# A change to a kernel

A Trainium2 kernel in raw Bass. Each change is traced through the code before it is run; then its result is given, and at the end why.

## The inputs

The reference program's inputs, by name, type and shape:

~~~text
L0_attn_x: float32 [4, 2048, 256]
L0_attn_in_proj_w: float32 [128, 256]
L0_attn_log_decay: float32 [64]
L0_attn_frequency: float32 [64]
L0_attn_coupling: float32 [4, 16, 16]
L0_attn_out_proj_w: float32 [256, 128]
L0_attn_gate_w: float32 [256, 256]
L0_attn_gate_b: float32 [256]
L0_attn_n1_g: float32 [256]
L0_attn_n1_b: float32 [256]
L0_attn_n2_g: float32 [256]
L0_attn_n2_b: float32 [256]
L0_attn_mlp_w1: float32 [1024, 256]
L0_attn_mlp_b1: float32 [1024]
L0_attn_mlp_w2: float32 [256, 1024]
L0_attn_mlp_b2: float32 [256]
L0_ffn_ln_gamma: float32 [256]
L0_ffn_ln_beta: float32 [256]
L0_ffn_fc1_q: int32 [256, 1024]
L0_ffn_fc1_scales: float32 [2, 1024]
L0_ffn_fc1_bias: float32 [1024]
L0_ffn_fc2_q: int32 [1024, 256]
L0_ffn_fc2_scales: float32 [8, 256]
L0_ffn_fc2_bias: float32 [256]
~~~

## The kernel

This version passes the check below. Parts that the changes do not touch are left out, as marked.

~~~python
from contextlib import ExitStack
import concourse.bass as bass
from concourse import mybir
F32 = mybir.dt.float32
F32R = mybir.dt.float32r
I32 = mybir.dt.int32
ALU = mybir.AluOpType
ACT = mybir.ActivationFunctionType
P = 128
EPS = 1e-5
ROUND_TO_INT = 12582912.0
ROUND_TO_13_BITS = 1536.0
INV_TWO_PI = 0.15915494309189535
TURN = 6.283185
def build(nc, x, in_proj_w, log_decay, frequency, coupling, out_proj_w, gate_w, gate_b, n1_g, n1_b,
          n2_g, n2_b, mlp_w1, mlp_b1, mlp_w2, mlp_b2, ln_gamma, ln_beta, fc1_q, fc1_scales, fc1_bias,
          fc2_q, fc2_scales, fc2_bias, out):
    B, T, D = x.shape
    K2 = in_proj_w.shape[0]
    K = K2 // 2
    H, KH, _ = coupling.shape
    M = mlp_w1.shape[0]
    KT = D // P
    MT = M // P
    PAIRS = MT // 2
    GT = 512
    ST = GT // P
    G = B * T // GT
    GB = T // GT
    SLOTS = 2 * PAIRS
# ... lines 31 to 34 left out
    with ExitStack() as ctx:
        def sb(name, shape, dt=F32):
            return ctx.enter_context(nc.sbuf_tensor(name, shape, dt))
        def sem(name):
            return ctx.enter_context(nc.semaphore(name))
# ... lines 40 to 47 left out
        cos_t = sb("cos_t", [P, T])
        sin_t = sb("sin_t", [P, T])
        decay = sb("decay", [P, GT])
# ... lines 51 to 55 left out
        carry_mask = sb("carry_mask", [P, GB])
# ... lines 57 to 73 left out
        beta_bias = dots[:, 0:1]
# ... lines 75 to 79 left out
        x_in = sb("x_in", [P, 2, ST, D])
        xn = sb("xn", [P, ST, D])
        xT_hi, xT_lo = (sb(f"xT_{h}", [P, KT, GT], F32R) for h in ("hi", "lo"))
        rot = sb("rot", [P, 2, GT])
        scanned = sb("scanned", [P, GT])
        turned_hi, turned_lo = (sb(f"turned_{h}", [P, GT], F32R) for h in ("hi", "lo"))
        gate = sb("gate", [P, ST, D])
        mid = sb("mid", [P, 4, ST * D])
        x1, x1b, x2n = (mid[:, k, :].rearrange("p (t d) -> p t d", d=D) for k in range(3))
        hid = mid[:, 3, :].rearrange("p (m n) -> p m n", n=GT)
        x1T_hi, x1T_lo = (sb(f"x1T_{h}", [P, KT, GT], F32R) for h in ("hi", "lo"))
# ... lines 91 to 93 left out
        yn, zb = (late[:, k, :].rearrange("p (t d) -> p t d", d=D) for k in (1, 3))
        yT_hi, yT_lo = (sb(f"yT_{h}", [P, KT, GT], F32R) for h in ("hi", "lo"))
        carry = sb("carry", [P, 1])
        y_shift = [sb(f"y_shift{k}", [P, ST]) for k in range(2)]
        class Stat:
            def __init__(self, name, double):
# ... lines 100 to 112 left out
                self.done = sem(f"{name}_done")
                self.partsd = sem(f"{name}_partsd")
                self.ratiod = sem(f"{name}_ratiod")
        st_x, st_1, st_2, st_y, st_z = (Stat(n, d) for n, d in
# ... lines 117 to 135 left out
        ps_acc = ctx.enter_context(nc.psum_tensor("ps_acc", [P, ST, D], F32))
        ps_aux = ctx.enter_context(nc.psum_tensor("ps_aux", [P, 2, GT], F32))
# ... lines 138 to 147 left out
        x_loaded = sem("x_loaded")
# ... lines 149 to 169 left out
        up_bias_made = sem("up_bias_made")
        fup_bias_made = sem("fup_bias_made")
        xn_done = sem("xn_done")
        xT_ps = sem("xT_ps")
        xT_hid, xT_lod = sem("xT_hid"), sem("xT_lod")
        beta_ps = sem("beta_ps")
        rot_done = sem("rot_done")
        turned_in = sem("turned_in")
        back_parts = sem("back_parts")
        scan_done = sem("scan_done")
        carry_done = sem("carry_done")
        back_done = sem("back_done")
# ... lines 182 to 191 left out
        x1T_hid, x1T_lod = sem("x1T_hid"), sem("x1T_lod")
# ... lines 193 to 195 left out
        down_done = sem("down_done")
        x2_done = sem("x2_done")
        y_done = sem("y_done")
        yn_done = sem("yn_done")
        yT_ps = sem("yT_ps")
        yT_hid, yT_lod = sem("yT_hid"), sem("yT_lod")
        zb_done = sem("zb_done")
        z_done = sem("z_done")
        z_shift = sem("z_shift")
        y_shift_done = sem("y_shift_done")
        z_scaled = sem("z_scaled")
        out_done = sem("out_done")
        def step(i, s):
            if isinstance(i, int) and (i == 0 or i == G):
                return s if i == 0 else SLOTS * G - 2 * PAIRS + s
            return i * SLOTS + (s - PAIRS)
        def over_rows(vec):
# ... lines 213 to 220 stand in the diff
                return [s for s in range(SLOTS) if (self.mlp if s < PAIRS else self.ffn)]
# ... lines 222 to 228 stand in the diff
        LOOP_FROM, LOOP_TO = 2, G - 2
        def run(eng, iteration):
            for i in range(-1, LOOP_FROM):
                iteration(i, i % 2, stages(i))
            with eng.Fori(0, (LOOP_TO - LOOP_FROM) // 2) as j:
                for u in range(2):
                    iteration(j * 2 + (LOOP_FROM + u), u, Stages())
# ... lines 236 to 239 left out
        def _(sp):
            def load_x(n, par):
                sp.dma_start(x_in[:, par, :, :], x_rows[n]).then_inc(x_loaded, 16)
            def rows(dst, batch, loaded):
                a = 0
                for _, vec, n in batch:
                    if vec.shape[0] == n * P:
                        sp.dma_start(dst[a:a + n, :], vec.rearrange("(k p) -> k p", p=P)).then_inc(loaded, 16)
                    else:
                        for half in range(2):
                            sp.dma_start(dst[a:a + 1, half * K:(half + 1) * K],
# ... lines 251 to 262 left out
            sp.wait_ge(st_x.agg, 1)
# ... lines 264 to 276 left out
            def iteration(i, par, on):
                if on.final:
                    sp.wait_ge(out_done, i - 1)
                    sp.dma_start(out_rows[i - 2], zb).then_inc(stored, 16)
                if on.mlp and on.next_stat:
                    sp.wait_ge(y_done, i + 1)
                    sp.dma_start(x_in[:, par, :, :], x_rows[i + 2]).then_inc(x_loaded, 16)
# ... lines 284 to 286 left out
        def _(pool):
# ... lines 288 to 294 left out
            nc.gpsimd.memset(carry_mask[:, 0:1], 0.0).then_inc(const_made, 1)
            nc.gpsimd.memset(carry_mask[:, 1:GB], 1.0).then_inc(const_made, 1)
# ... lines 297 to 302 left out
            nc.gpsimd.memset(tiny[K:K2, 4:5], TURN).then_inc(const_made, 1)
            pool.wait_ge(const_made, 10)
            def stat(st, n, free):
# ... lines 306 to 317 left out
                nc.gpsimd.tensor_tensor(st.shift[:, :], st.neg[:, :], st.r[:, :], ALU.mult).then_inc(st.done, 1)
                if st.double:
# ... lines 320 to 322 left out
                    nc.gpsimd.tensor_tensor(st.ratio[:, :], st.parts[:, 0, :], st.parts[:, 1, :],
                                            ALU.mult).then_inc(st.ratiod, 1)
# ... lines 325 to 340 left out
            def dequantise(k, w, loaded):
                pool.wait_ge(loaded, 32)
                nc.gpsimd.tensor_scalar(w, w.bitcast(I32), -128.0, 0.0, ALU.add, ALU.add).then_inc(centred, 1)
                pool.wait_ge(centred, k + 1)
                nc.gpsimd.tensor_tensor(w, w, ffn_scale, ALU.mult).then_inc(deq_done, 1)
# ... lines 346 to 348 left out
            def iteration(i, par, on):
                if on.final:
                    def free_z():
                        if not isinstance(i, int) or i > 2:
                            pool.wait_ge(z_scaled, i - 2)
                    stat(st_z, i - 2, free_z)
                    pool.wait_ge(y_shift_done, i - 1)
                    pool.wait_ge(st_z.done, i - 1)
                    nc.gpsimd.tensor_tensor(st_z.neg[:, :], st_z.shift[:, :], y_shift[par][:, :],
                                            ALU.add).then_inc(z_shift, 1)
                    pool.wait_ge(z_scaled, i - 1)
                    nc.gpsimd.tensor_tensor(zb, zb, y[par], ALU.add).then_inc(out_done, 1)
# ... lines 361 to 365 left out
                if on.mlp:
                    def free_2():
                        if not isinstance(i, int) or i > 0:
                            pool.wait_ge(y_done, i)
                    stat(st_2, i, free_2)
                    nc.gpsimd.tensor_tensor(y_shift[par][:, :], st_2.neg[:, :], st_2.r[:, :], ALU.mult).then_inc(
                        y_shift_done, 1)
                    def free_y():
                        if not isinstance(i, int) or i > 0:
                            pool.wait_ge(yn_done, i)
                            pool.wait_ge(zb_done, i)
# ... lines 377 to 379 left out
                if on.front:
                    pool.wait_ge(x1_done, i + 2)
                    if on.mlp:
                        pool.wait_ge(y_done, i + 1)
                    if isinstance(i, int) and i == -1:
                        pool.wait_ge(rest_bc_in, 16 * 3)
                    nc.gpsimd.tensor_tensor(x1b, x1, over_rows(mlp_b2_bc), ALU.add).then_inc(x1b_done, 1)
# ... lines 387 to 392 left out
        def _(pe):
# ... lines 394 to 400 left out
            transpose(ps_acc[:, 0, 0:NEARLY], early_rows[:, :]).then_inc(cols_ps, 1)
# ... lines 402 to 412 left out
            def finish_small_weights():
                pe.wait_ge(coup_made, 1)
                pe.wait_ge(outT_done, 1)
                nc.tensor.matmul(staged(1)[:, GT:GT + D], coup[:], outT, start=True, stop=True).then_inc(prep_T, 1)
# ... lines 417 to 422 left out
                transpose(ps_acc[:, 2, 0:NREST], rest_rows[:, :]).then_inc(cols_ps, 1)
# ... lines 424 to 448 left out
            def turn_rows(src, done):
# ... lines 450 to 452 left out
                last.then_inc(done, 1)
# ... lines 454 to 460 left out
            def up(i, s):
                k = step(i, s)
                w_hi, w_lo, a_hi, a_lo = (wup_hi, wup_lo, x1T_hi, x1T_lo) if s < PAIRS else (fup_hi, fup_lo, yT_hi, yT_lo)
                if s == 0:
                    pe.wait_ge(x1T_hid, i + 1)
                    pe.wait_ge(x1T_lod, i + 1)
                    if isinstance(i, int) and i == 0:
                        pe.wait_ge(prep_hi, 6)
                        pe.wait_ge(prep_lo, 6)
                if isinstance(i, int) and i == 1 and s == 0:
                    pe.wait_ge(fup_bias_made, 1)
                if s == PAIRS:
                    pe.wait_ge(yT_hid, i)
                    pe.wait_ge(yT_lod, i)
                    if isinstance(i, int) and i == 1:
                        pe.wait_ge(flo_done, 2)
                if not isinstance(k, int) or k >= 2:
                    pe.wait_ge(act_done, k - 1)
                for h in range(2):
                    m = 2 * (s % PAIRS) + h
                    for c in range(KT):
                        last = three(ps_hid[:, s % 2, h, :], w_hi[:, c, m * P:(m + 1) * P],
                                     w_lo[:, c, m * P:(m + 1) * P], a_hi[:, c, :], a_lo[:, c, :],
                                     start=(c == 0), stop=(c == KT - 1))
                last.then_inc(up_done, 1)
            def down(i, s):
                k = step(i, s)
                w_hi, w_lo = (wdown_hi, wdown_lo) if s < PAIRS else (fdown_hi, fdown_lo)
                first, final = s % PAIRS == 0, s % PAIRS == PAIRS - 1
                if isinstance(i, int) and i == 0 and s == 0:
                    pe.wait_ge(cols_done, 2)
                    pe.wait_ge(gate_bias_made, 1)
                if s == 0 and (not isinstance(i, int) or i >= 2):
                    pe.wait_ge(z_done, i - 1)
                if s == PAIRS:
                    if isinstance(i, int) and i == G:
                        pe.wait_ge(z_done, i - 1)
# ... lines 498 to 501 left out
                for h in range(2):
                    m = 2 * (s % PAIRS) + h
                    for t in range(ST):
                        tile = slice(t * P, (t + 1) * P)
                        last = rows_product(ps_acc, t, hid_hi[:, s % 2, h, tile], hid_lo[:, s % 2, h, tile],
                                            w_hi[:, m, :], w_lo[:, m, :], first and h == 0, final and h == 1)
                last.then_inc(down_done, 1)
# ... lines 509 to 523 stand in the diff
                        pe.wait_ge(xn_done, n + 1)
                        turn_rows(xn, xT_ps)
# ... lines 526 to 532 stand in the diff
                            last = three(ps_aux[:, 0, :], win_hi[:, c, :], win_lo[:, c, :],
                                         xT_hi[:, c, :], xT_lo[:, c, :], start=(c == 0), stop=(c == KT - 1))
# ... lines 535 to 540 stand in the diff
                            for t in range(ST):
                                tile = slice(t * P, (t + 1) * P)
                                last = rows_product(aux_rows, t, xT_hi[:, c, tile], xT_lo[:, c, tile],
                                                    wgate_hi[:, c, :], wgate_lo[:, c, :], c == 0, c == KT - 1)
                        last.then_inc(gate_ps, 1)
                        if first:
                            turn_down_weights(0)
                    if s == on.out and on.front:
# ... lines 549 to 551 left out
                        for t in range(ST):
                            tile = slice(t * P, (t + 1) * P)
# ... lines 554 to 556 left out
                        if first:
                            turn_down_weights(1)
                    if s == on.turn2 and on.front:
# ... lines 560 to 562 left out
                    if s == 0 and on.final:
                        if not isinstance(i, int) or i != G:
                            down(i - 1, SLOTS - 1)
                    elif s > 0 and s - 1 in on.slots():
                        down(i, s - 1)
                        if s == PAIRS and isinstance(i, int) and i == 0:
# ... lines 569 to 571 left out
        def _(act):
# ... lines 573 to 579 left out
            for part in range(2):
                act.dma_start(coup_raw[part * K:(part + 1) * K, :],
# ... lines 582 to 584 left out
            def small_weights():
                act.wait_ge(cols_done, 1)
                act.wait_ge(prep_T, 1)
                for k in range(KT):
                    scaled(win_hi[:, k, :], staged(0)[:, k * P:(k + 1) * P], col("n1_g", k))
                    last = scaled(wgate_hi[:, k, :], staged(0)[:, GT + k * D:GT + (k + 1) * D], col("n1_g", k))
                last.then_inc(prep_hi, 1)
                nc.scalar.activation(tiny[:, 5:6], col("log_decay"), ACT.Tanh, scale=0.5).then_inc(decay_tanh, 1)
            def tables():
                act.wait_ge(tables_arg, 1)
                nc.scalar.activation(sin_t[:, 0:TAB], tab[2], ACT.Sin, scale=tiny[:, 4:5]).then_inc(tables_sin, 1)
                act.wait_ge(tables_arg, 2)
                nc.scalar.activation(cos_t[:, 0:TAB], tab[0], ACT.Sin, scale=TURN).then_inc(tables_sin, 1)
            def out_weights():
                act.wait_ge(prep_T, 3)
                scaled(wout_hi[:, :], staged(1)[:, GT:GT + D]).then_inc(prep_hi, 1)
            def up_weights(k):
                act.wait_ge(cols_done, 2)
                act.wait_ge(prep_T, 4 + k)
                scaled(wup_hi[:, k, :], staged(k), col("n2_g", k)).then_inc(prep_hi, 1)
# ... lines 605 to 608 left out
            def ffn_up_weights():
                act.wait_ge(deq_done, 1)
                for k in range(KT):
                    last = scaled(fup_hi[:, k, :], ffn_up[:, k * M:(k + 1) * M], col("gamma", k))
                last.then_inc(fhi_done, 1)
            def ffn_down_weights():
                act.wait_ge(deq_done, 2)
                scaled(fdown_hi[:, :, :].rearrange("p c d -> p (c d)"), ffn_down, 0.5).then_inc(fhi_done, 1)
            def norm_rows(dst, src, st, done):
                for t in range(ST):
                    last = scaled(dst[:, t, :], src[:, t, :], st.r[:, t:t + 1], st.shift[:, t:t + 1])
                last.then_inc(done, 1)
            def high(dst, done):
                scaled(dst[:, :, :].rearrange("p a n -> p (a n)"),
                       ps_aux[:, :, :].rearrange("p a n -> p (a n)")).then_inc(done, 1)
            def activate(i, s):
                k = step(i, s)
                bias = up_bias if s < PAIRS else fup_bias
                act.wait_ge(up_done, k + 1)
                if not isinstance(k, int) or k >= 1:
                    act.wait_ge(lo_done, k)
                if not isinstance(k, int) or k >= 2:
                    act.wait_ge(down_done, k - 1)
                for h in range(2):
                    m = 2 * (s % PAIRS) + h
                    nc.scalar.activation(hid[:, h, :], ps_hid[:, s % 2, h, :], ACT.Silu, bias=bias[:, m:m + 1])
                    last = nc.scalar.activation(hid_hi[:, s % 2, h, :], ps_hid[:, s % 2, h, :], ACT.Silu,
                                                bias=bias[:, m:m + 1])
                last.then_inc(act_done, 1)
            def iteration(i, par, on):
# ... lines 639 to 653 stand in the diff
                    if s == PAIRS and isinstance(i, int) and i == 1:
# ... lines 655 to 676 stand in the diff
                            last = scaled(zb[:, t, :], zb[:, t, :], st_z.r[:, t:t + 1], st_z.neg[:, t:t + 1])
                        last.then_inc(z_scaled, 1)
                    if s == on.gate and on.front:
                        if first:
                            up_weights(1)
                        act.wait_ge(back_done, n + 1)
                        scaled(turned_hi[:, :], rot[:, 0, :]).then_inc(turned_hid, 1)
                        act.wait_ge(gate_pre, n + 1)
                        nc.scalar.activation(gate[:, :, :], gate[:, :, :], ACT.Tanh, scale=0.5).then_inc(gate_done, 1)
                        if first:
                            down_weights(0)
                            down_weights(1)
                        if second:
                            ffn_down_weights()
# ... lines 691 to 701 stand in the diff
            made = [0]
            def link(ins):
                made[0] += 1
                ins.then_inc(dve_setup, 1)
                dve.wait_ge(dve_setup, made[0])
            def staged(b):
                return ps_hid[:, b, :, :].rearrange("p a n -> p (a n)")
            def stats(st, src, n):
                if not isinstance(n, int) or n >= 1:
                    dve.wait_ge(st.done, n)
                for t in range(ST):
                    last = nc.vector.bn_stats(st.raw[:, t, :], src[:, t, :])
                last.then_inc(st.bn, 1)
                dve.wait_ge(dve_setup, 1)
                dve.wait_ge(st.bn, n + 1)
                for t in range(ST):
                    last = nc.vector.bn_aggr(st.mv[:, t, :], st.raw[:, t, :])
                last.then_inc(st.agg, 1)
            link(nc.vector.memset(decay[:], 0.0))
            dve.wait_ge(x_loaded, 16)
            stats(st_x, x_in[:, 0, :, :], 0)
            dve.wait_ge(cols_ps, 1)
            nc.vector.tensor_copy(vec_cols[:, 0:NEARLY], ps_acc[:, 0, 0:NEARLY]).then_inc(cols_done, 1)
            dve.wait_ge(cols_done, 1)
            turns, whole, coarse, fine = (tiny[:, k:k + 1] for k in range(4))
            link(nc.vector.tensor_scalar(turns, col("frequency"), INV_TWO_PI, None, ALU.mult))
            link(nc.vector.tensor_scalar(whole, turns, ROUND_TO_INT, -ROUND_TO_INT, ALU.add, ALU.add))
            link(nc.vector.tensor_tensor(turns, turns, whole, ALU.subtract))
            link(nc.vector.tensor_scalar(coarse, turns, ROUND_TO_13_BITS, -ROUND_TO_13_BITS, ALU.add, ALU.add))
            link(nc.vector.tensor_tensor(fine, turns, coarse, ALU.subtract))
            def dot(k, src, vec):
                link(nc.vector.tensor_tensor_reduce(out=junk, in0=src, in1=vec, scale=1.0, scalar=0.0,
                                                    op0=ALU.mult, op1=ALU.add, accum_out=dots[:, k:k + 1]))
            def low(dst, src, scale, hi, done=None):
                last = nc.vector.scalar_tensor_tensor(out=dst, in0=src, scalar=scale, in1=hi.bitcast(F32),
                                                      op0=ALU.mult, op1=ALU.subtract)
                if done:
                    last.then_inc(done, 1)
# ... lines 740 to 745 left out
            link(nc.vector.tensor_tensor(gate_col[:], dots[:, 1:1 + KT], vec_cols[:, a:a + KT], ALU.add))
# ... lines 747 to 752 left out
            nc.vector.tensor_scalar(outT, staged(1)[:, 0:D], 0.5, None, ALU.mult).then_inc(outT_done, 1)
# ... lines 754 to 758 left out
            def setup_columns():
                dve.wait_ge(gate_bias_ps, 1)
                nc.vector.tensor_copy(gate_bias[:], ps_acc[:, 1, 0:D]).then_inc(gate_bias_made, 1)
                dve.wait_ge(cols_ps, 2)
                nc.vector.tensor_copy(vec_cols[:, NEARLY:NROW], ps_acc[:, 2, 0:NREST]).then_inc(cols_done, 1)
                dve.wait_ge(cols_done, 2)
            def tables():
                pos = cos_t[:, 0:TAB]
                link(nc.vector.tensor_scalar(tab[0], pos, coarse, None, ALU.mult))
                link(nc.vector.tensor_scalar(tab[1], tab[0], ROUND_TO_INT, -ROUND_TO_INT, ALU.add, ALU.add))
                link(nc.vector.tensor_tensor(tab[0], tab[0], tab[1], ALU.subtract))
                link(nc.vector.scalar_tensor_tensor(out=tab[0], in0=pos, scalar=fine, in1=tab[0],
                                                    op0=ALU.mult, op1=ALU.add))
                link(nc.vector.tensor_scalar(tab[1], tab[0], ROUND_TO_INT, -ROUND_TO_INT, ALU.add, ALU.add))
                nc.vector.tensor_tensor(tab[2], tab[0], tab[1], ALU.subtract).then_inc(tables_arg, 1)
                dve.wait_ge(tables_arg, 1)
                link(nc.vector.tensor_scalar(tab[0], tab[0], 0.25, None, ALU.add))
                link(nc.vector.tensor_scalar(tab[1], tab[0], ROUND_TO_INT, -ROUND_TO_INT, ALU.add, ALU.add))
                nc.vector.tensor_tensor(tab[0], tab[0], tab[1], ALU.subtract).then_inc(tables_arg, 1)
# ... lines 778 to 781 left out
            def out_weights():
                dve.wait_ge(prep_hi, 2)
                low(wout_lo[:, :], staged(1)[:, GT:GT + D], 1.0, wout_hi[:, :], prep_lo)
            def up_weights(k):
                dve.wait_ge(prep_hi, 3 + k)
                low(wup_lo[:, k, :], staged(k), col("n2_g", k), wup_hi[:, k, :], prep_lo)
            def up_biases():
                dve.wait_ge(w1_in, 32)
                dve.wait_ge(rest_bc_in, 16 * 3)
                for m in range(MT):
                    dot(1 + KT + m, w1_rows(m), n2_b_bc)
                a = cols["b1"][0]
                nc.vector.tensor_tensor(up_bias[:], dots[:, 1 + KT:], vec_cols[:, a:a + MT],
                                        ALU.add).then_inc(up_bias_made, 1)
            def down_weights(half):
                dve.wait_ge(prep_hi, 5 + half)
                part = slice(half * MT // 2, (half + 1) * MT // 2)
                low(wdown_lo[:, part, :].rearrange("p c d -> p (c d)"), staged(half), 1.0,
                    wdown_hi[:, part, :].rearrange("p c d -> p (c d)"), prep_lo)
            def save_starts():
                dve.wait_ge(tables_sin, 2)
                nc.vector.tensor_copy(starts[:, 0, :], cos_t[:, GT:TAB])
                nc.vector.tensor_copy(starts[:, 1, :], sin_t[:, GT:TAB]).then_inc(starts_done, 1)
            def later_table(q):
                if q == 1:
                    dve.wait_ge(starts_done, 1)
                c0, s0 = cos_t[:, 0:GT], sin_t[:, 0:GT]
                part = slice(q * GT, (q + 1) * GT)
                c, s_ = starts[:, 0, q:q + 1], starts[:, 1, q:q + 1]
                nc.vector.tensor_scalar(rot[:, 0, :], s0, s_, None, ALU.mult)
                link(nc.vector.tensor_scalar(rot[:, 1, :], c0, s_, None, ALU.mult))
                nc.vector.scalar_tensor_tensor(out=cos_t[:, part], in0=c0, scalar=c, in1=rot[:, 0, :],
                                               op0=ALU.mult, op1=ALU.subtract)
                link(nc.vector.scalar_tensor_tensor(out=sin_t[:, part], in0=s0, scalar=c, in1=rot[:, 1, :],
                                                    op0=ALU.mult, op1=ALU.add))
            def ffn_up_weights():
                dve.wait_ge(fhi_done, 1)
                for k in range(KT):
                    low(fup_lo[:, k, :], ffn_up[:, k * M:(k + 1) * M], col("gamma", k), fup_hi[:, k, :],
                        flo_done if k == KT - 1 else None)
            def ffn_up_bias():
                dve.wait_ge(fbias_ps, 1)
                b = cols["fb1"][0]
                nc.vector.tensor_tensor(fup_bias[:], ps_hid[:, 0, 0, 0:MT], vec_cols[:, b:b + MT],
                                        ALU.add).then_inc(fup_bias_made, 1)
            def ffn_down_weights():
                dve.wait_ge(fhi_done, 2)
                low(fdown_lo[:, :, :].rearrange("p c d -> p (c d)"), ffn_down, 0.5,
                    fdown_hi[:, :, :].rearrange("p c d -> p (c d)"), flo_done)
            def wide(buf):
                return buf.rearrange("p a n -> p (a n)")
            def low_of_aux(dst, hi, done):
                nc.vector.tensor_tensor(wide(dst[:, :, :]), wide(ps_aux[:, :, :]),
                                        wide(hi[:, :, :]).bitcast(F32), ALU.subtract).then_inc(done, 1)
            def low_of_hidden(i, s):
                k = step(i, s)
                dve.wait_ge(act_done, k + 1)
                if not isinstance(k, int) or k >= 2:
                    dve.wait_ge(down_done, k - 1)
                nc.vector.tensor_tensor(wide(hid_lo[:, s % 2, :, :]), wide(hid),
                                        wide(hid_hi[:, s % 2, :, :]).bitcast(F32),
                                        ALU.subtract).then_inc(lo_done, 1)
            def iteration(i, par, on):
# ... lines 845 to 867 stand in the diff
                            tables()
                            out_weights()
                            setup_columns()
# ... lines 871 to 913 stand in the diff
                                                ALU.subtract).then_inc(turned_lod, 1)
                        dve.wait_ge(gate_ps, n + 1)
                        nc.vector.tensor_tensor(gate[:, :, :], aux_rows, over_rows(gate_bias[:]),
                                                ALU.add).then_inc(gate_pre, 1)
                        if first:
                            up_weights(1)
                        if second:
                            ffn_up_weights()
                    if s == on.out and on.front:
                        dve.wait_ge(gate_done, n + 1)
                        dve.wait_ge(out_ps, n + 1)
                        nc.vector.scalar_tensor_tensor(out=gate[:, :, :], in0=gate[:, :, :], scalar=1.0,
                                                       in1=aux_rows, op0=ALU.add, op1=ALU.mult).then_inc(gated, 1)
                    if s == 4 and on.mlp:
                        dve.wait_ge(down_done, step(i, PAIRS - 1) + 1)
                        dve.wait_ge(x1b_done, i + 1)
                        nc.vector.tensor_tensor(x1b, ps_acc[:, :, :], x1b, ALU.add).then_inc(x2_done, 1)
                    if s == on.out and on.front:
                        dve.wait_ge(st_x.ratiod, n + 1)
                        dve.wait_ge(gated, n + 1)
                        if on.mlp:
                            dve.wait_ge(x1b_done, n)
                            dve.wait_ge(x2n_done, n)
                        for t in range(ST):
                            last = nc.vector.scalar_tensor_tensor(
                                out=x1[:, t, :], in0=xn[:, t, :], scalar=st_x.ratio[:, t:t + 1],
                                in1=gate[:, t, :], op0=ALU.mult, op1=ALU.add)
                        last.then_inc(x1_done, 1)
                        dve.wait_ge(x1_done, n + 1)
                        stats(st_1, x1, n)
                        if first:
                            dve.wait_ge(x_loaded, 16 * 2)
# ... lines 946 to 952 stand in the diff
                        if second:
                            ffn_up_bias()
                            link(nc.vector.tensor_scalar(fc2_half[:], fc2_b_bc, 0.5, None, ALU.mult))
                    if s == 5 and on.ffn:
                        dve.wait_ge(st_y.ratiod, i)
                        if on.final:
                            dve.wait_ge(stored, 16 * (i - 1))
                        for t in range(ST):
                            last = nc.vector.scalar_tensor_tensor(
# ... lines 962 to 990 stand in the diff
        "L0_attn_n2_g", "L0_attn_n2_b", "L0_attn_mlp_w1", "L0_attn_mlp_b1", "L0_attn_mlp_w2", "L0_attn_mlp_b2",
        "L0_ffn_ln_gamma", "L0_ffn_ln_beta", "L0_ffn_fc1_q", "L0_ffn_fc1_scales", "L0_ffn_fc1_bias",
        "L0_ffn_fc2_q", "L0_ffn_fc2_scales", "L0_ffn_fc2_bias"]
def kernel(**inputs):
    import numpy as np
    import concourse.bacc as bacc
    from concourse.bass_utils import run_bass_kernel_spmd
# ... lines 998 to 1008 left out
~~~

## The check

Each version is built for the chip and then run in the instruction-level simulator with its race detector on. The run must end, and the outputs must be finite and agree with the reference within bounds. A version can fail by a data race, a semaphore race, a deadlock, NaN or inf, wrong values, a read of memory that it has not written, or a refusal by the build. The simulator fills memory that was never written with NaN and refuses most reads of bytes that still belong to an earlier tile. The race detector takes semaphore waits and drains, with what follows from them, as order. Queue order serves between TensorE's matmuls and transposes, except in the row-tile case below; on another engine it does not order a compute instruction's write after an earlier compute instruction's read, whatever the distance. It also counts as data races, when nothing orders them, two engines on one PSUM bank and 32-partition quadrant, reads included; two matmuls from different row tiles of one tiling mode into one bank and quadrant; and two Pool instructions in which different Q7 cores both read or both write the same 16 partitions, the cores being counted from each operand's start partition. A wait on an engine's compute instruction covers its earlier compute instructions. Most reads of SBUF or PSUM bytes last written under another tensor's name are refused, padding included.

## Change 1, to the kernel above

~~~diff
--- before.py
+++ after.py
@@ -213,8 +213,9 @@
             return vec.unsqueeze(1).to_broadcast([P, ST, D])
         class Stages:
             def __init__(self, front=True, mlp=True, ffn=True, final=True, next_stat=True,
-                         turn=1, beta=2, gate=3, out=4, norm=6, turn2=7, close=2):
+                         turn_y=0, turn=1, beta=2, gate=3, out=4, norm=6, turn2=7, close=2):
                 self.front, self.mlp, self.ffn, self.final, self.next_stat = front, mlp, ffn, final, next_stat
+                self.turn_y = turn_y
                 self.turn, self.beta, self.gate, self.out = turn, beta, gate, out
                 self.norm, self.turn2, self.close = norm, turn2, close
             def slots(self):
@@ -222,7 +223,9 @@
         def stages(i):
             on = dict(front=i + 1 < G, mlp=0 <= i < G, ffn=1 <= i <= G, final=2 <= i, next_stat=i + 2 < G)
             if i == 0:
-                on.update(turn=0, beta=1, gate=2, out=3, norm=4, turn2=5)
+                on.update(turn=-0.5, beta=0, gate=1, out=2, norm=3, turn2=4)
+            if i == 1:
+                on.update(turn_y=2.5, turn=3, beta=3.5, gate=4, out=5)
             if i == G:
                 on.update(close=PAIRS)
             return Stages(**on)
@@ -509,15 +512,13 @@
             def iteration(i, par, on):
                 n = i + 1
                 first = isinstance(i, int) and i == -1
-                for s in range(SLOTS):
-                    if s in on.slots():
-                        up(i, s)
-                    if s == 0 and on.ffn:
+                def turns(place):
+                    if place == on.turn_y and on.ffn:
                         if isinstance(i, int) and i == G:
                             down(i - 1, SLOTS - 1)
                         pe.wait_ge(yn_done, i)
                         turn_rows(yn, yT_ps)
-                    if s == on.turn and on.front:
+                    if place == on.turn and on.front:
                         if on.ffn:
                             pe.wait_ge(yT_hid, i)
                             pe.wait_ge(yT_lod, i)
@@ -526,7 +527,7 @@
                         if first:
                             finish_small_weights()
                             turn_up_weights(0)
-                    if s == on.beta and on.front:
+                    if place == on.beta and on.front:
                         pe.wait_ge(xT_hid, n + 1)
                         pe.wait_ge(xT_lod, n + 1)
                         for c in range(KT):
@@ -535,6 +536,11 @@
                         last.then_inc(beta_ps, 1)
                         if first:
                             turn_up_weights(1)
+                for s in range(SLOTS):
+                    turns(s - 0.5)
+                    if s in on.slots():
+                        up(i, s)
+                    turns(s)
                     if s == on.gate and on.front:
                         pe.wait_ge(rot_done, n + 1)
                         for c in range(KT):
@@ -639,15 +645,36 @@
                 n = i + 1
                 first = isinstance(i, int) and i == -1
                 second = isinstance(i, int) and i == 0
+                third = isinstance(i, int) and i == 1
                 def norm_x():
                     act.wait_ge(st_x.done, n + 1)
                     if not isinstance(n, int) or n >= 1:
                         act.wait_ge(x1_done, n)
                     norm_rows(xn, x_in[:, 1 - par, :, :], st_x, xn_done)
+                def turns(place):
+                    if place == on.turn_y and on.ffn:
+                        act.wait_ge(yT_ps, i)
+                        high(yT_hi, yT_hid)
+                        if third:
+                            norm_x()
+                    if place == on.turn and on.front:
+                        act.wait_ge(xT_ps, n + 1)
+                        high(xT_hi, xT_hid)
+                        if first:
+                            out_weights()
+                            up_weights(0)
+                            tables()
+                def norm_y(m, p):
+                    act.wait_ge(st_y.done, m + 1)
+                    if not isinstance(m, int) or m >= 1:
+                        act.wait_ge(zb_done, m)
+                    norm_rows(yn, y[p], st_y, yn_done)
                 if second:
                     norm_x()
-                    act.wait_ge(up_bias_made, 1)
                 for s in range(SLOTS):
+                    turns(s - 0.5)
+                    if s == 0 and second:
+                        act.wait_ge(up_bias_made, 1)
                     if s == on.turn2 and on.front:
                         act.wait_ge(x1T_ps, n + 1)
                         high(x1T_hi, x1T_hid)
@@ -655,22 +682,18 @@
                         act.wait_ge(fup_bias_made, 1)
                     if s in on.slots():
                         activate(i, s)
-                    if s == 0 and on.ffn:
-                        act.wait_ge(yT_ps, i)
-                        high(yT_hi, yT_hid)
-                    if s == 0 and on.front and not second:
+                    if s == 0 and on.ffn and not third:
+                        turns(s)
+                    if s == 0 and on.front and not second and not third:
                         norm_x()
                         if first:
                             small_weights()
-                    if s == on.turn and on.front:
-                        act.wait_ge(xT_ps, n + 1)
-                        high(xT_hi, xT_hid)
-                        if first:
-                            out_weights()
-                            up_weights(0)
-                            tables()
-                        if second:
-                            ffn_up_weights()
+                    if s > 0:
+                        turns(s)
+                    if s == 0 and second:
+                        ffn_up_weights()
+                    if s == 1 and third:
+                        norm_y(0, 0)
                     if s == on.close and on.final:
                         act.wait_ge(z_shift, i - 1)
                         for t in range(ST):
@@ -691,11 +714,8 @@
                     if s == on.norm and on.front:
                         act.wait_ge(st_1.done, n + 1)
                         norm_rows(x2n, x1, st_1, x2n_done)
-                    if s == 7 and on.mlp:
-                        act.wait_ge(st_y.done, i + 1)
-                        if not isinstance(i, int) or i >= 1:
-                            act.wait_ge(zb_done, i)
-                        norm_rows(yn, y[par], st_y, yn_done)
+                    if s == 7 and on.mlp and not second:
+                        norm_y(i, par)
             run(act, iteration)
         @block.vector
         def _(dve):
@@ -845,23 +865,51 @@
                 n = i + 1
                 first = isinstance(i, int) and i == -1
                 second = isinstance(i, int) and i == 0
-                for s in range(SLOTS):
-                    if s == on.turn2 and on.front:
-                        dve.wait_ge(x1T_hid, n + 1)
-                        low_of_aux(x1T_lo, x1T_hi, x1T_lod)
-                    if s in on.slots():
-                        low_of_hidden(i, s)
-                    if s == 0 and on.ffn:
+                third = isinstance(i, int) and i == 1
+                def recur():
+                    if isinstance(n, int):
+                        table = slice(n % GB * GT, (n % GB + 1) * GT)
+                        place = slice(n % GB, n % GB + 1)
+                    else:
+                        table = bass.ts(n % GB, GT)
+                        place = bass.ts(n % GB, 1)
+                    halves = ((slice(0, K), slice(K, K2)), (slice(K, K2), slice(0, K)))
+                    dve.wait_ge(beta_ps, n + 1)
+                    nc.vector.scalar_tensor_tensor(out=rot[:, 0, :], in0=ps_aux[:, 0, :], scalar=beta_bias,
+                                                   in1=cos_t[:, table], op0=ALU.add, op1=ALU.mult)
+                    for to, of in halves:
+                        last = nc.vector.scalar_tensor_tensor(
+                            out=rot[to, 1, :], in0=ps_aux[of, 0, :], scalar=beta_bias[of, :],
+                            in1=sin_t[of, table], op0=ALU.add, op1=ALU.mult)
+                    last.then_inc(rot_done, 1)
+                    if second:
+                        low_of_hidden(0, 0)
+                    dve.wait_ge(rot_done, n + 1)
+                    nc.vector.tensor_tensor(rot[:, 0, :], rot[:, 0, :], rot[:, 1, :],
+                                            ALU.add).then_inc(turned_in, 1)
+                    if isinstance(n, int) and n == 0:
+                        start = 0.0
+                    else:
+                        nc.vector.tensor_tensor(carry[:], scanned[:, GT - 1:GT], carry_mask[:, place],
+                                                ALU.mult).then_inc(carry_done, 1)
+                        dve.wait_ge(carry_done, n)
+                        start = carry[:]
+                    dve.wait_ge(turned_in, n + 1)
+                    nc.vector.tensor_tensor_scan(scanned[:], decay[:], rot[:, 0, :], start, ALU.mult,
+                                                 ALU.add).then_inc(scan_done, 1)
+                    dve.wait_ge(scan_done, n + 1)
+                    nc.vector.tensor_tensor(rot[:, 0, :], scanned[:], cos_t[:, table], ALU.mult)
+                    for to, of in halves:
+                        last = nc.vector.tensor_tensor(rot[to, 1, :], scanned[of, :], sin_t[of, table], ALU.mult)
+                    last.then_inc(back_parts, 1)
+                    dve.wait_ge(back_parts, n + 1)
+                    nc.vector.tensor_tensor(rot[:, 0, :], rot[:, 0, :], rot[:, 1, :],
+                                            ALU.subtract).then_inc(back_done, 1)
+                def turns(place):
+                    if place == on.turn_y and on.ffn:
                         dve.wait_ge(yT_hid, i)
                         low_of_aux(yT_lo, yT_hi, yT_lod)
-                    if s == 0 and on.final:
-                        dve.wait_ge(down_done, step(i - 1, SLOTS - 1) + 1)
-                        nc.vector.tensor_tensor(zb, ps_acc[:, :, :], zb, ALU.add).then_inc(z_done, 1)
-                        dve.wait_ge(z_done, i - 1)
-                        if not isinstance(i, int) or i > 2:
-                            dve.wait_ge(z_scaled, i - 2)
-                        stats(st_z, zb, i - 2)
-                    if s == on.turn and on.front:
+                    if place == on.turn and on.front:
                         dve.wait_ge(xT_hid, n + 1)
                         low_of_aux(xT_lo, xT_hi, xT_lod)
                         if first:
@@ -871,43 +919,49 @@
                             up_weights(0)
                             decay_table()
                             save_starts()
-                    if s == on.beta and on.front:
-                        if isinstance(n, int):
-                            table = slice(n % GB * GT, (n % GB + 1) * GT)
-                            place = slice(n % GB, n % GB + 1)
-                        else:
-                            table = bass.ts(n % GB, GT)
-                            place = bass.ts(n % GB, 1)
-                        halves = ((slice(0, K), slice(K, K2)), (slice(K, K2), slice(0, K)))
-                        dve.wait_ge(beta_ps, n + 1)
-                        nc.vector.scalar_tensor_tensor(out=rot[:, 0, :], in0=ps_aux[:, 0, :], scalar=beta_bias,
-                                                       in1=cos_t[:, table], op0=ALU.add, op1=ALU.mult)
-                        for to, of in halves:
-                            last = nc.vector.scalar_tensor_tensor(
-                                out=rot[to, 1, :], in0=ps_aux[of, 0, :], scalar=beta_bias[of, :],
-                                in1=sin_t[of, table], op0=ALU.add, op1=ALU.mult)
-                        last.then_inc(rot_done, 1)
-                        dve.wait_ge(rot_done, n + 1)
-                        nc.vector.tensor_tensor(rot[:, 0, :], rot[:, 0, :], rot[:, 1, :],
-                                                ALU.add).then_inc(turned_in, 1)
-                        if isinstance(n, int) and n == 0:
-                            start = 0.0
-                        else:
-                            nc.vector.tensor_tensor(carry[:], scanned[:, GT - 1:GT], carry_mask[:, place],
-                                                    ALU.mult).then_inc(carry_done, 1)
-                            dve.wait_ge(carry_done, n)
-                            start = carry[:]
-                        dve.wait_ge(turned_in, n + 1)
-                        nc.vector.tensor_tensor_scan(scanned[:], decay[:], rot[:, 0, :], start, ALU.mult,
-                                                     ALU.add).then_inc(scan_done, 1)
-                        dve.wait_ge(scan_done, n + 1)
-                        nc.vector.tensor_tensor(rot[:, 0, :], scanned[:], cos_t[:, table], ALU.mult)
-                        for to, of in halves:
-                            last = nc.vector.tensor_tensor(rot[to, 1, :], scanned[of, :], sin_t[of, table], ALU.mult)
-                        last.then_inc(back_parts, 1)
-                        dve.wait_ge(back_parts, n + 1)
-                        nc.vector.tensor_tensor(rot[:, 0, :], rot[:, 0, :], rot[:, 1, :],
-                                                ALU.subtract).then_inc(back_done, 1)
+                    if place == on.beta and on.front:
+                        recur()
+                def add_y(m, p):
+                    dve.wait_ge(st_2.done, m + 1)
+                    if on.final:
+                        dve.wait_ge(out_done, m - 1)
+                    for t in range(ST):
+                        last = nc.vector.scalar_tensor_tensor(
+                            out=y[p][:, t, :], in0=x1b[:, t, :], scalar=st_2.r[:, t:t + 1],
+                            in1=x_in[:, p, t, :], op0=ALU.mult, op1=ALU.add)
+                    last.then_inc(y_done, 1)
+                def stats_of_y(m, p):
+                    dve.wait_ge(y_done, m + 1)
+                    stats(st_y, y[p], m)
+                def stats_of_next(m, p):
+                    dve.wait_ge(x_loaded, 16 * (m + 3))
+                    stats(st_x, x_in[:, p, :, :], m + 2)
+                for s in range(SLOTS):
+                    turns(s - 0.5)
+                    if s == on.turn2 and on.front:
+                        dve.wait_ge(x1T_hid, n + 1)
+                        low_of_aux(x1T_lo, x1T_hi, x1T_lod)
+                    if s in on.slots() and not (second and s == 0):
+                        low_of_hidden(i, s)
+                    if s == 0 and third:
+                        add_y(0, 0)
+                        stats_of_y(0, 0)
+                    if s == 1 and third:
+                        later_table(2)
+                        stats_of_next(0, 0)
+                    if s == 2 and third:
+                        ffn_down_weights()
+                    if s == 0:
+                        turns(s)
+                    if s == 0 and on.final:
+                        dve.wait_ge(down_done, step(i - 1, SLOTS - 1) + 1)
+                        nc.vector.tensor_tensor(zb, ps_acc[:, :, :], zb, ALU.add).then_inc(z_done, 1)
+                        dve.wait_ge(z_done, i - 1)
+                        if not isinstance(i, int) or i > 2:
+                            dve.wait_ge(z_scaled, i - 2)
+                        stats(st_z, zb, i - 2)
+                    if s > 0:
+                        turns(s)
                     if s == on.gate and on.front:
                         dve.wait_ge(turned_hid, n + 1)
                         nc.vector.tensor_tensor(turned_lo[:, :], rot[:, 0, :], turned_hi[:, :].bitcast(F32),
@@ -946,7 +1000,6 @@
                             stats(st_x, x_in[:, 1, :, :], 1)
                             down_weights(0)
                             down_weights(1)
-                            up_biases()
                     if s == 5 and on.mlp:
                         dve.wait_ge(x2_done, i + 1)
                         stats(st_2, x1b, i)
@@ -962,29 +1015,17 @@
                                 out=zb[:, t, :], in0=yn[:, t, :], scalar=st_y.ratio[:, t:t + 1],
                                 in1=fc2_half[:], op0=ALU.mult, op1=ALU.add)
                         last.then_inc(zb_done, 1)
-                    if s == 5 and on.mlp:
-                        dve.wait_ge(st_2.done, i + 1)
-                        if on.final:
-                            dve.wait_ge(out_done, i - 1)
-                        for t in range(ST):
-                            last = nc.vector.scalar_tensor_tensor(
-                                out=y[par][:, t, :], in0=x1b[:, t, :], scalar=st_2.r[:, t:t + 1],
-                                in1=x_in[:, par, t, :], op0=ALU.mult, op1=ALU.add)
-                        last.then_inc(y_done, 1)
-                    if s == 6 and on.mlp:
-                        dve.wait_ge(y_done, i + 1)
-                        stats(st_y, y[par], i)
+                    if s == 5 and on.mlp and not second:
+                        add_y(i, par)
+                    if s == 6 and on.mlp and not second:
+                        stats_of_y(i, par)
                     if s == 7 and first:
+                        up_biases()
                         later_table(1)
-                    if s == 7 and second:
-                        later_table(2)
-                    if s == 0 and isinstance(i, int) and i == 1:
-                        ffn_down_weights()
-                    if s == 7 and isinstance(i, int) and i == 1:
+                    if s == 7 and third:
                         later_table(3)
-                    if s == 7 and on.next_stat and not first:
-                        dve.wait_ge(x_loaded, 16 * (i + 3))
-                        stats(st_x, x_in[:, par, :, :], i + 2)
+                    if s == 7 and on.next_stat and not first and not second:
+                        stats_of_next(i, par)
             run(dve, iteration)
 _INS = ["L0_attn_x", "L0_attn_in_proj_w", "L0_attn_log_decay", "L0_attn_frequency", "L0_attn_coupling",
         "L0_attn_out_proj_w", "L0_attn_gate_w", "L0_attn_gate_b", "L0_attn_n1_g", "L0_attn_n1_b",
~~~

### Trace

1. The diff, in order.
 - `Stages` gains `turn_y=0`.
 - `stages(0)` goes to turn -0.5, beta 0, gate 1, out 2, norm 3, turn2 4; `stages(1)` gets turn_y 2.5, turn 3, beta 3.5, gate 4, out 5.
 - PE: yn turn, xn turn and beta move into `turns(place)`, called at s-0.5 before `up` and at s after it. Bank space: `ps_aux`. Semaphores, among others: `yn_done`, `xn_done`, `xT_ps`, `beta_ps`.
 - ACT: the same split; for i=0 the `up_bias_made` wait goes after `turns(-0.5)`; `ffn_up_weights` goes after slot 0; for i=1 `norm_x` follows yT; `norm_y(0, 0)` goes from i=0 slot 7 to i=1 slot 1.
 - DVE: `recur`, `add_y`, `stats_of_y`, `stats_of_next` become functions; those for block 0 go from i=0 to i=1; `low_of_hidden(0, 0)` sits inside `recur`; `up_biases` goes to slot 7 of i=-1; `later_table(2)` and `ffn_down_weights` move within i=1.

2. Slot numbers. The printed constants 4, 5 and 7 fit PAIRS = 4, SLOTS = 8. `step(0, s)` = s, `step(1, 0)` = 4, `step(1, 3)` = 7. The i=0 slots with hidden work are 0 to 3.

3. PE at i=0, s=0. New order: `turns(-0.5)`, `up(0, 0)`, `turns(0)`. In the first, `on.ffn` is false, so the only wait is `pe.wait_ge(xn_done, n + 1)`, that is xn_done >= 2, then `turn_rows(xn, xT_ps)`. The result is read by `high` from `ps_aux[:, :, :]`, so the transposes write `ps_aux`.
 What was in `ps_aux` last? At i=-1, turn2=7, the transposed x2n. Its readers are ACT `high(x1T_hi, x1T_hid)` and DVE `low_of_aux(x1T_lo, x1T_hi, x1T_lod)`, which reads `wide(ps_aux[:, :, :])`. Formerly turn was 0, after `up(0, 0)`, whose s == 0 branch waits `x1T_hid` >= 1 and `x1T_lod` >= 1. Now those two waits come after the new write.

4. Does xn_done >= 2 cover both readers? It is the second increment of ACT's `norm_rows(xn, ...)`, issued at the start of i=0, after ACT's `high(x1T_hi)` at i=-1 slot 7. A wait on an ACT compute instruction covers its earlier compute instructions, so the ACT read is ordered.
 The DVE read: `norm_x` for n=1 waits `st_x.done` >= 2 and `x1_done` >= 1. DVE issues the x1_done increment at i=-1 slot 4 (`on.out`), and `stats(st_x, x_in[:, 1, :, :], 1)` in the same slot. `low_of_aux(x1T_lo)` comes at slot 7, later on DVE. Neither wait reaches it.

5. Other paths to x1T_lod. PE after turn2 of i=-1: slots 0 to 6 are past, no `down` follows because `on.slots()` is empty at i=-1. ACT after its `high` of slot 7: no `activate`, no norm; the `up_bias_made` wait, which would now cover the DVE read because `up_biases` runs after it in slot 7, has been put after `turns(-0.5)`, hence after xn_done and outside its cause. Lines 560 to 562 and the Pool lines around the st_x statistic are left out; the printed statistic inputs (agg from slot 4) do not need x1T_lod. So on the printed lines the PE write and the DVE read have no order.

6. Is it a conflict at all? x1T_hid releases both sides at once: DVE starts its 1024-column read, and ACT goes on to `norm_x`, then PE writes the same two banks on all quadrants. The Trainium skill's PSUM page says engines must be guarded by bank and quadrant, and a TensorE write against a VectorE read collides. Queue order on ACT delays the PE write in time but is not an order against DVE.

7. Deadlock at i=0? DVE: xT_lo, then `recur` waits beta_ps >= 2. PE needs `up(0, 0)` and xT_lod >= 2, both reachable. Inside `recur`, `low_of_hidden(0, 0)` waits act_done >= 1: ACT has passed xT, and `up_bias_made` came at i=-1 slot 7. PE gate at slot 1 waits rot_done, issued before `low_of_hidden`. `down(0, 0)` gets lo_done 1 from there. This closes.

8. `ffn_up_bias` waits `fbias_ps`. Would out=2 put it ahead of `low_of_hidden(0, 3)`? It stands under `if s == 5 and on.mlp:`, not under `on.out`, so lo_done 4 comes first. No cycle.

9. Early turn2=4 at i=0: x1T_hi is overwritten while `up(0, 3)` reads it? PE issues `up(0, 3)` in slot 3, the transposes in slot 4, and MATMULs complete in program order (TensorE page), so x1T_ps >= 2 covers the read. x2n is rewritten at ACT slot 3 after ACT itself waited x1T_ps >= 1. DVE writes x1 for n=1 after x1b_done >= 1 and x2n_done >= 1. Ordered.

10. Block 0 tail at i=1. `add_y(0, 0)` runs at slot 0 after `st_2.done` >= 1, reading x1b; Pool rewrites x1b only after y_done >= 1. SP refills `x_in[:, 0]` after y_done >= 1, and `stats_of_next(0, 0)` waits x_loaded >= 48. Pool's st_y statistic follows agg; ACT `norm_y` at slot 1 waits `st_y.done` >= 1. Pool must reach st_1 for n=1 before st_y; its place is left out, but the old slot 5 order (x1T low before the st_2 stats) already needs it ahead of st_2. Closes as far as printed.

11. i=1 `ps_aux`: turn_y at 2.5 follows `up(1, 0)`, which waits x1T_hid and x1T_lod >= 2. turn at 3 waits yT_hid and yT_lod >= 1; beta waits xT_lod >= 3. `later_table(2)` writes rot at slot 1, after back and turned reads covered through out_ps, and cos_t part 2 is read by `recur` at slot 4. `flo_done` 2 comes at slot 2, before `up(1, 4)`. No fault here.

12. `up_biases` at slot 7: the first use of up_bias is `activate(0, 0)`, after the moved wait. Closed; the storage behind `w1_rows` is left out.

13. Weighing. The definite fault on the printed lines is step 5: PE transposes of xn for n=1 write `ps_aux` with no order after DVE's x1T low-part read, since the covering x1T_lod wait in `up(0, 0)` now comes second. No deadlock stands before it. A hidden wait in the Pool or turn2 lines could still supply the order. The forecast is a data race on PSUM.

Verdict before the run: it fails with a data race (chance of passing: 14 in 100).

### Result

The version failed with a data race.

~~~text
PsumBankConflict: PSUM bank conflict (core 0): PE WRITE(ps_aux) and the earlier DVE READ(ps_aux) both use PSUM bank 6, partitions 0-31, and nothing orders them: the earlier instruction is DVE instruction #83 and engine PE is only synchronized with DVE instructions through #80.
Prior Instruction I-3817 : DVE TensorTensor wait:S[x1T_hid]>=1 out=[dt.float32r@x1T_lo_set:[[1024, 128], [1, 1024]]] in=[dt.float32@ps_aux_set:[[1024, 128], [1, 1024]], dt.float32@x1T_hi_set:[[1024, 128], [1, 1024]]] op=AluOpType.subtract  update:S[x1T_lod]++1
Current Instruction I-670 :  PE Matmult wait:S[xn_done]>=2 out=[dt.float32@ps_aux_set:[[1024, 128], [1, 128]]] in=[dt.float32@ident_set:[[128, 128], [1, 128]], dt.float32@xn_set:[[1024, 128], [1, 128]]] start_tensor_calc=True stop_tensor_calc=True is_transpose=True tile_size=(128, 128) tile_position=(0, 0) 
~~~

## Trying a fix

Steps 3 to 5 found this fault. PE's I-670 is the `turn_rows(xn, xT_ps)` write after `xn_done` >= 2. DVE's #83, I-3817, is the x1T low-part read of bank 6, which raises `x1T_lod` to 1; PE is covered only through #80. The early transposes need that count first.

~~~diff
--- before.py
+++ after.py
@@ -520,4 +520,6 @@
                         turn_rows(yn, yT_ps)
                     if place == on.turn and on.front:
+                        if isinstance(i, int) and i == 0:
+                            pe.wait_ge(x1T_lod, n)
                         if on.ffn:
                             pe.wait_ge(yT_hid, i)
~~~

At i=0 the wait asks for `x1T_lod` >= 1, which DVE raises at i=-1 slot 7 before `up_biases`, so it orders the whole read and needs nothing from the early turn: no cycle. The early place stays. Beta, gate and out reuse `ps_aux` behind waits for their readers. The remaining risk is a second fault in the moved block 0 tail, where Pool's order and some storage are left out; on the printed lines that order closes. Chance of passing: 77 in 100.

The patched version passed the check.

The run confirms that the patch cures the fault and bears out the forecast; the patched version was not run on a chip. The `x1T_lod` wait orders the read and keeps the early turn. It gives up only the overlap of the `xn` transposes with DVE's subtract, which was the fault. "Beta, gate and out reuse `ps_aux` behind waits for their readers": for out this guesses at lines 549 to 551.

## Why change 1 failed

Deciding rule: two engines on one PSUM bank and quadrant need an order. The check applies it, and the Trainium skill's PSUM page states it for silicon: overlap raises `PSUM_COLLISION`, and colliding reads mostly return wrong data. On silicon the low part could therefore be spoiled if the two overlap. Before the change, the waits at the head of `up(0, 0)` stood ahead of these transposes on PE.

The trace in hindsight. Steps 3 to 5 decided it, and they hold. The message settles the doubt left in steps 5 and 13, whether a left-out Pool or turn2 line might supply the order: none does. The patched version's pass agrees with steps 7 to 12 that no other fault stops the check.

Steps 10 and 12 rested partly on left-out lines. Step 2 inferred PAIRS = 4 from printed constants.

Step 1 is false in saying that `later_table(2)` moves within i=1: it goes from slot 7 of i=0 to slot 1 of i=1, while `ffn_down_weights` does move within i=1. Step 6 is false in saying that `x1T_hid` releases both sides: there DVE alone waits on it, while ACT goes on in its own queue and the PE transposes wait on `xn_done`. Neither slip touches the verdict.

To carry over. When a PSUM access is moved ahead of another block on its engine, list the waits that block held and check that each earlier access by another engine to the same bank and quadrant, reads included, is still covered; a wait that covers one of two readers need not cover the other.
